# A change to a kernel

A Trainium2 kernel in raw Bass. Each change is traced through the code before it is run; then its result is given, and at the end why.

## The inputs

From the reference program:

~~~python
kernel_name = 'mk_decoder_preln_d1_seqx_r4_6c532a'
~~~

The reference program's inputs, by name, type and shape:

~~~text
x: float32 [16, 128, 512]
ctx_2048: float32 [16, 128, 512]
L0_attn_w_qkv: float32 [512, 1536]
L0_attn_w_proj: float32 [512, 512]
L0_xattn_w: float32 [512]
L0_xattn_u: float32 [512]
L0_ffn_Wg: float32 [8, 512]
L0_ffn_W1: float32 [8, 352, 512]
L0_ffn_W2: float32 [8, 352, 512]
L0_ffn_W3: float32 [8, 512, 352]
~~~

## The kernel

This version passes the check below. Parts that the changes do not touch are left out, as marked.

~~~python
from contextlib import ExitStack
import concourse.bass as bass
from concourse import mybir
F32 = mybir.dt.float32
F32R = mybir.dt.float32r
U32 = mybir.dt.uint32
I32 = mybir.dt.int32
ALU = mybir.AluOpType
ACT = mybir.ActivationFunctionType
AX_X = mybir.AxisListType.X
P = 128
D = 512
KD = D // P
H = 16
HD = D // H
HB = P // HD
NEG = -1e38
EPS = 1e-5
E = 8
FH = 352
KF = 3
W12 = KD * 2 * FH
WE = W12 + KF * D
NS = 40
WH = WE // 2
SCALE = float(HD) ** -0.5
CONSTS = [("ident", P), ("cos", HD), ("sin", HD), ("iota", P), ("tri", P), ("ones", P), ("mask", P),
          ("thr", 15), ("tok", 32), ("spare", 1)]
def wait_prev(eng, sem, n):
    if isinstance(n, int) and n <= 0:
        return
    eng.wait_ge(sem, n)
def decoder(nc, x, ctxT, w_qkv, w_proj, wkv_wu, wgT, w_moe, consts, x3_dram, out):
    B = x.shape[0] // P
    with ExitStack() as ctx:
        def sb(name, shape, dt=F32):
            return ctx.enter_context(nc.sbuf_tensor(name, shape, dt))
        def ps(name, shape):
            return ctx.enter_context(nc.psum_tensor(name, shape, F32))
        def sem(name):
            return ctx.enter_context(nc.semaphore(name))
        t0 = ps("t0", [P, D])
        vp = ps("vp", [P, D])
        qk_ps = ps("qk_ps", [P, 2, D])
        tp = ps("tp", [P, 2, D])
        so = ps("so", [P, 2, D])
        xres = sb("xres", [P, B, D])
        wbig = sb("wbig", [P, 4 * WE], F32R)
        q3 = KD * 3 * D
        wqkv_hi = wbig[:, 0:q3].rearrange("p (k n) -> p k n", k=KD)
        wqkv_lo = wbig[:, q3:2 * q3].rearrange("p (k n) -> p k n", k=KD)
        wproj_hi = wbig[:, 2 * q3:2 * q3 + KD * D].rearrange("p (k n) -> p k n", k=KD)
        wproj_lo = wbig[:, 2 * q3 + KD * D:2 * q3 + 2 * KD * D].rearrange("p (k n) -> p k n", k=KD)
        wexp = wbig[:].rearrange("p (b s n) -> p b s n", b=2, s=2)
        wraw = sb("wraw", [P, WE])
        cst = sb("cst", [P, consts.shape[1]])
        rot = wraw[:, 0:2 * D].rearrange("p (w n) -> p w n", w=2)
        qk = wraw[:, 2 * D:4 * D].rearrange("p (w n) -> p w n", w=2)
        at = {}
        off = 0
# ... lines 61 to 103 left out
        mv3 = sb("mv3", [P, 2])
        bst3 = sb("bst3", [P, 6])
        rstd3 = sb("rstd3", [P, 2])
        eps_c = sb("eps_c", [P, 1])
        hold = sb("hold", [P, 1])
        x3n = sb("x3n", [P, D])
        scratch = sb("scratch", [P, 4 * 2048])
        wqkv_raw = scratch[:, 0:KD * 3 * D].rearrange("p (k n) -> p k n", k=KD)
        wproj_raw = scratch[:, KD * 3 * D:].rearrange("p (k n) -> p k n", k=KD)
        prob = scratch[:, 0:2048].rearrange("p (h n) -> p h n", h=H)
        probT = scratch[:, 2048:4096].rearrange("p (h n) -> p h n", h=H)
        relu = scratch[:, 4096:6144].rearrange("p (s n) -> p s n", s=4)
        ez = scratch[:, 6144:8192].rearrange("p (s n) -> p s n", s=4)
        apq = relu[:, 0:2]
        x3T = relu[:, 2]
        hsb = qT[:].rearrange("p k n -> p (k n)")[:, 0:KF * P]
        gsb = kT[:, 0:FH]
        ea = kk
        names = """const_in w_tab_in wg_in stats1 mean1 lnv1 rstd1_ok xn_ok xnT_ps xhi xlo q_ps k_ps v_ps
        rope_a rope_b rope_c qk_ok ropeq_read ropek_read v_ok qT_ps kT_ps qT_ok kb_ok zero_ok s_ps
        mx_ok nb_ok exp_ok pt_ps pt_ok pv_ps rinv_ok o_ok oT_ps ohi olo proj_ps x1_ok st2 mv2_ok
        ln2 rs2 kn_ok knT_ps kT_ok vT_in ev_ok tab_ok om_ok kk_ok dm_ok rla rlb ea_ok ez_ok p_ok q_ok ap_ok
        nd_ok lnd rd_ok y_ok yT_ps x2_ok st3 mv3_ok ln3 rs3 x3_ok x3_out ones_ok wsplit_act wsplit_dve
        out_done wraw_in wlo_ok whi_ok x2_out spare_out x3T_ps x3T_ok sc_ps sc_ok top_ok oh_ok
        ds_ok e12_ok rk_ps sl_ok sel_ok inv_ps tab_set step m_idg m_xg m_xT m_xhi m_xlo m_gu m_silu m_h m_hT
        m_hhi m_hlo m_y m_yok m_sc held held_x held_y""".split()
        s = {n: sem(n) for n in names}
        x_in = [sem(f"x_in{g}") for g in range(4)]
        wq_in = [sem(f"wq_in{k}") for k in range(KD)]
        wp_in = sem("wp_in")
        groups = [(0, 1), (1, 4), (4, 10), (10, B)]
        block = ctx.enter_context(nc.Block())
        def schedule(eng, body):
            for i in range(5):
                body(i, True, i >= 1, i >= 2, i >= 3, i >= 4)
            with eng.Fori(5, B) as i:
                body(i, True, True, True, True, True)
            for i in range(B, B + 4):
                body(i, False, i < B + 1, i < B + 2, i < B + 3, True)
        def slots(eng, body):
            n = eng.value_load(nslot[0:1, 0:1], min_val=E - 3, max_val=NS - 4) + 3
            for k in range(3):
                body(k, True, k >= 1, k >= 2)
            with eng.Fori(3, n) as k:
                body(k, True, True, True)
            body(n, False, True, True)
            body(n + 1, False, False, True)
        def split_next(eng, k, rest):
            code = eng.value_load(tab[0:1, 1, bass.ds(k - 2, 1)], min_val=8, max_val=8 * E + 7)
            for half in range(2):
                with eng.If((code >> half) & 1 == 1):
                    other = (code >> 2) & 1
                    nxt = code >> 3
                    a = half * WH
                    hi = wexp[:, bass.ds(other, 1), 0, a:a + WH].rearrange("p o n -> p (o n)")
                    lo = wexp[:, bass.ds(other, 1), 1, a:a + WH].rearrange("p o n -> p (o n)")
                    if rest:
                        eng.wait_ge(s["whi_ok"], 2 * nxt + half + 1)
                        nc.vector.tensor_tensor(lo, wraw[:, a:a + WH], hi.bitcast(F32), ALU.subtract).then_inc(s["wlo_ok"], 1)
                    else:
                        if half == 0:
                            wait_prev(eng, s["m_y"], k - 2)
                            eng.wait_ge(s["wraw_in"], 16 * (nxt + 1))
                        nc.scalar.activation(hi, wraw[:, a:a + WH], ACT.Copy).then_inc(s["whi_ok"], 1)
        sel_p = wexp[:, 1].rearrange("p s n -> p (s n)")[:, 0:2 * B * P].rearrange("p (a n) -> p a n", n=P)
        sel_v = wexp[:, 1].rearrange("p s n -> p (s n)")[:, 2 * B * P:2 * B * (P + 3 * NS)].rearrange(
            "p (a v n) -> p a v n", v=3, n=NS)
        pos = [0]
        def tmp(*shape):
            n = 1
            for d in shape:
                n *= d
            a = scratch[:, pos[0]:pos[0] + n]
            pos[0] += n
            if len(shape) == 1:
                return a
            names = "abcd"[:len(shape)]
            return a.rearrange(f"p ({' '.join(names)}) -> p {' '.join(names)}", **dict(zip(names, shape)))
        top8, idx8 = tmp(B, 8), tmp(B, 8).bitcast(U32)
        ds12, e12 = tmp(B), tmp(B)
        idxf, oh = tmp(2, B), tmp(2, B, E)
        picked3 = tmp(B, E)
        picked = picked3.rearrange("p b e -> p (b e)")
        vals = tmp(2 * B, 3)
        @block.gpsimd
        def _(pool):
            def rotate(i, A, Bs, U, C, Ds):
                e = i - 4
                if Ds:
                    pool.wait_ge(s["rd_ok"], e + 1)
                    wait_prev(pool, s["yT_ps"], e)
                    nc.gpsimd.tensor_tensor(yT[:], apq[:, 0, :], rden[:], ALU.mult).then_inc(s["y_ok"], 1)
                if A:
                    for w, read in enumerate(("ropeq_read", "ropek_read")):
                        pool.wait_ge(s["rope_a"], 2 * i + w + 1)
                        pool.wait_ge(s[read], 2 * i + 2)
                        nc.gpsimd.tensor_tensor(qk[:, w, :], qk[:, w, :], rot[:, w, :], ALU.add).then_inc(s["qk_ok"], 1)
            schedule(pool, rotate)
            pool.wait_ge(s["x3_out"], 16 * B)
            pool.wait_ge(s["x2_out"], 16 * B)
            pool.wait_ge(s["spare_out"], 32)
            pool.wait_ge(s["tab_set"], 1)
            nc.gpsimd.memset(holdp[:], 0.0).then_inc(s["held"], 1)
            pool.wait_ge(s["held"], 1)
            def gather():
                nc.gpsimd.indirect_dma_start(xn[:], None, x3_dram, bass.IndirectOffsetOnAxis(ap=idg[:], axis=0)).then_inc(s["m_xg"], 16)
            pool.wait_ge(s["m_idg"], 1)
            gather()
            def carry(c, sem):
                nc.gpsimd.tensor_tensor(holdp[:, c:c + 1], holdp[:, 2:3], holdp[:, 2:3], ALU.add).then_inc(sem, 1)
            def moe(k, X, M1, M2):
                if X:
                    wait_prev(pool, s["held_x"], k)
                    pool.wait_ge(s["m_idg"], k + 2)
                    carry(0, s["held_x"])
                    gather()
                if M2:
                    wait_prev(pool, s["held_y"], k - 2)
                    pool.wait_ge(s["m_yok"], k - 1)
                    carry(1, s["held_y"])
                    nc.gpsimd.indirect_dma_start(out, bass.IndirectOffsetOnAxis(ap=ids_out[:], axis=0), o_sb[:], None,
                                                 compute_op=ALU.add).then_inc(s["m_sc"], 16)
            slots(pool, moe)
            n = pool.value_load(nslot[0:1, 0:1], min_val=E - 3, max_val=NS - 4) + 3
            pool.wait_ge(s["m_sc"], 16 * n)
            pool.wait_ge(s["m_xg"], 16 * (n + 1))
        @block.sync
        def _(sp):
            sp.dma_start(cst[:], consts).then_inc(s["const_in"], 16)
            xv = x.rearrange("(b t) d -> t b d", t=P)
            sp.dma_start(xres[:, 0:1, :], xv[:, 0:1, :]).then_inc(x_in[0], 16)
            for k in range(KD):
                sp.dma_start(wqkv_raw[:, k, :], w_qkv[k * P:(k + 1) * P, :]).then_inc(wq_in[k], 16)
            sp.dma_start(wproj_raw, w_proj.rearrange("(k p) n -> p k n", p=P)).then_inc(wp_in, 16)
            sp.dma_start(wg_sb[:], wgT).then_inc(s["wg_in"], 16)
            sp.dma_start(wu_in[:], wkv_wu).then_inc(s["w_tab_in"], 16)
            for g, (a, b) in enumerate(groups[1:]):
                sp.dma_start(xres[:, a:b, :], xv[:, a:b, :]).then_inc(x_in[g + 1], 16)
            sp.wait_ge(s["zero_ok"], 1)
            sp.dma_start(x3_dram[B * P:B * P + P, :], o_sb[:]).then_inc(s["spare_out"], 16)
            sp.dma_start(out[B * P:B * P + P, :], o_sb[:]).then_inc(s["spare_out"], 16)
            def body(i, A, Bs, U, C, Ds):
                if C:
                    c = i - 3
                    wait_prev(sp, s["ev_ok"], c)
                    sp.dma_start(vT[:].rearrange("p (k t) -> p k t", k=KD), ctxT[bass.ds(c, 1)].rearrange("o p k t -> p (o k) t")).then_inc(s["vT_in"], 16)
                if Ds:
                    e = i - 4
                    sp.wait_ge(s["x2_ok"], e + 1)
                    sp.dma_start(out[bass.ds(e * P, P), :], xres[:, bass.ds(e, 1), :].rearrange("p o n -> p (o n)")).then_inc(s["x2_out"], 16)
                    sp.wait_ge(s["x3_ok"], e + 1)
                    sp.dma_start(x3_dram[bass.ds(e * P, P), :], x3n[:]).then_inc(s["x3_out"], 16)
            schedule(sp, body)
            sp.wait_ge(s["kT_ps"], B)
            for e in range(E):
                wait_prev(sp, s["wlo_ok"], 2 * e)
                sp.dma_start(wraw[:], w_moe[e]).then_inc(s["wraw_in"], 16)
            sp.wait_ge(s["x2_out"], 16 * B)
            sp.wait_ge(s["x3_out"], 16 * B)
        @block.tensor
        def _(pe):
            def three(dst, k, hi, lo, w_hi, w_lo, first, last):
                pe.matmul(dst, hi[:, k, :], w_hi, start=first, stop=False)
                pe.matmul(dst, hi[:, k, :], w_lo, start=False, stop=False)
                return pe.matmul(dst, lo[:, k, :], w_hi, start=False, stop=last)
            def turn(dst, src):
                for k in range(KD):
                    mm = pe.transpose(dst[:, k * P:(k + 1) * P], src[:, k * P:(k + 1) * P], idm)
                return mm
            def project(dst, hi, lo, w_hi, w_lo, a):
                for k in range(KD):
                    mm = three(dst, k, hi, lo, w_hi[:, k, a:a + D], w_lo[:, k, a:a + D], k == 0, k == KD - 1)
                return mm
            pe.wait_ge(s["const_in"], 16)
            def body(i, A, Bs, U, C, Ds):
                t, u, c, e = i - 1, i - 2, i - 3, i - 4
                def score(j):
                    pe.matmul(so[:, j % 2, :], qT[:, j, :], kblk[:, j].rearrange("p r n -> p (r n)"),
                              start=True, stop=True).then_inc(s["s_ps"], 1)
                def turn_prob(j):
                    pe.wait_ge(s["exp_ok"], 4 * t + j + 1)
                    for r in range(HB):
                        mm = pe.transpose(tp[:, j % 2, r * P:(r + 1) * P], prob[:, HB * j + r, :], idm)
                    mm.then_inc(s["pt_ps"], 1)
                def pv(j):
                    for r in range(HB):
                        h = HB * j + r
                        a = (h % 8) * (HD + 1)
                        mm = pe.matmul(so[:, h // 8, a:a + HD + 1], probT[:, h, :], vext[:, h, :], start=True, stop=True)
                    mm.then_inc(s["pv_ps"], 1)
                if C:
                    pe.wait_ge(s["kn_ok"], c + 1)
                    if isinstance(i, int) and i <= 4:
                        pe.wait_ge(s["xlo"], i)
                    else:
                        pe.wait_ge(s["sc_ok"], e)
                    turn(t0[:], kn).then_inc(s["knT_ps"], 1)
                if Bs:
# ... lines 302 to 305 left out
                if Bs:
                    if isinstance(i, int) and i <= 2:
                        wait_prev(pe, s["v_ok"], t)
                    else:
                        pe.wait_ge(s["x1_ok"], i - 2)
                    project(vp[:], xnT_hi, xnT_lo, wqkv_hi, wqkv_lo, 2 * D).then_inc(s["v_ps"], 1)
                if A:
                    pe.wait_ge(s["xn_ok"], i + 1)
                    if C:
                        pe.wait_ge(s["kT_ok"], c + 1)
                    else:
                        wait_prev(pe, s["xlo"], i)
                    turn(t0[:], xn).then_inc(s["xnT_ps"], 1)
# ... lines 319 to 324 left out
                if U:
                    pe.wait_ge(s["o_ok"], 2 * u + 2)
                    if Bs:
                        pe.wait_ge(s["v_ok"], t + 1)
                    else:
                        pe.wait_ge(s["x1_ok"], u)
                    turn(vp[:], o_sb).then_inc(s["oT_ps"], 1)
                if A:
                    if isinstance(i, int) and i == 0:
                        pe.wait_ge(s["wsplit_dve"], KD)
                        pe.wait_ge(s["wsplit_act"], KD)
# ... lines 336 to 346 left out
                if Ds:
# ... lines 348 to 350 left out
                    elif C:
                        pe.wait_ge(s["kT_ok"], c + 1)
                    else:
                        pe.wait_ge(s["sc_ok"], e)
                    turn(t0[:], yT).then_inc(s["yT_ps"], 1)
                if U:
                    if isinstance(i, int) and i == 2:
                        pe.wait_ge(s["wsplit_dve"], KD + 1)
                        pe.wait_ge(s["wsplit_act"], KD + 1)
# ... lines 360 to 364 left out
                for k in range(KD):
                    if A:
                        mm = three(qk_ps[:, 1, :], k, xnT_hi, xnT_lo, wqkv_hi[:, k, D:2 * D], wqkv_lo[:, k, D:2 * D],
                                   k == 0, k == KD - 1)
                        if k == KD - 1:
                            mm.then_inc(s["k_ps"], 1)
                    if Bs and k < 2:
                        if k == 0:
                            pe.wait_ge(s["exp_ok"], 4 * t + 3)
# ... lines 374 to 380 left out
                if Ds:
                    pe.wait_ge(s["x3_ok"], e + 1)
                    turn(t0[:], x3n).then_inc(s["x3T_ps"], 1)
                if Bs:
                    pe.wait_ge(s["pt_ok"], 4 * t + 3)
                    pv(2)
                if Ds:
                    if isinstance(i, int) and i == 4:
                        pe.wait_ge(s["wg_in"], 16)
                    pe.wait_ge(s["x3T_ok"], e + 1)
                    for k in range(KD):
                        mm = pe.matmul(t0[:, 0:E], x3T[:, k * P:(k + 1) * P], wg_sb[:, k, :], start=k == 0, stop=k == KD - 1)
                    mm.then_inc(s["sc_ps"], 1)
                if Bs:
                    pe.wait_ge(s["pt_ok"], 4 * t + 4)
                    pv(3)
            schedule(pe, body)
            pe.wait_ge(s["oh_ok"], 3)
            pe.matmul(t0[:, 0:P], at["tri"], picked, start=True, stop=True)
            pe.matmul(t0[:, P:2 * P], at["ones"], picked, start=True, stop=True).then_inc(s["rk_ps"], 1)
            pe.wait_ge(s["sel_ok"], 2)
            for a in range(2 * B):
                mm = pe.matmul(vp[:, 0:3 * NS], sel_p[:, a, :], sel_v[:, a].rearrange("p v n -> p (v n)"),
                               start=a == 0, stop=a == 2 * B - 1)
            mm.then_inc(s["inv_ps"], 1)
            pe.wait_ge(s["tab_set"], 1)
            def moe(k, X, M1, M2):
                if M1 or M2:
                    code = pe.value_load(tab[0:1, 0, bass.ds(k - 1, 1)], min_val=2, max_val=2 * E + 3)
                    par2 = code & 1
                    need = code >> 1
                    par1 = (need + 1) & 1
                if M2:
                    pe.wait_ge(s["m_h"], k - 1)
                    wait_prev(pe, s["m_hlo"], k - 2)
                    for f in range(KF):
                        n = min(P, FH - f * P)
                        mm = pe.transpose(vp[0:n, f * P:(f + 1) * P], hsb[:, f * P:f * P + n], idm)
                    mm.then_inc(s["m_hT"], 1)
                if X:
                    pe.wait_ge(s["m_xg"], 16 * (k + 1))
                    wait_prev(pe, s["m_xlo"], k)
                    turn(t0[:], xn).then_inc(s["m_xT"], 1)
                if M1:
                    pe.wait_ge(s["wlo_ok"], 2 * need)
                    pe.wait_ge(s["m_xlo"], k)
                    wait_prev(pe, s["m_h"], k - 1)
                    for g in range(2):
                        for f in range(KD):
                            a = f * 2 * FH + g * FH
                            w_hi = wexp[:, bass.ds(par1, 1), 0, a:a + FH].rearrange("p o n -> p (o n)")
                            w_lo = wexp[:, bass.ds(par1, 1), 1, a:a + FH].rearrange("p o n -> p (o n)")
                            mm = three(qk_ps[:, g, 0:FH], f, xnT_hi, xnT_lo, w_hi, w_lo, f == 0, f == KD - 1)
                    mm.then_inc(s["m_gu"], 1)
                if M2:
                    pe.wait_ge(s["m_hlo"], k - 1)
                    wait_prev(pe, s["m_yok"], k - 2)
                    for f in range(KF):
                        n = min(P, FH - f * P)
                        a = W12 + f * D
                        w_hi = wexp[0:n, bass.ds(par2, 1), 0, a:a + D].rearrange("p o n -> p (o n)")
                        w_lo = wexp[0:n, bass.ds(par2, 1), 1, a:a + D].rearrange("p o n -> p (o n)")
                        mm = three(tp[:, 0, :], f, oT_hi[0:n], oT_lo[0:n], w_hi, w_lo, f == 0, f == KF - 1)
                    mm.then_inc(s["m_y"], 1)
            slots(pe, moe)
        @block.scalar
        def _(act):
            nc.scalar.preload_act_table_set("natural_log_exp_and_others")
            for k in range(KD):
                act.wait_ge(wq_in[k], 16)
                nc.scalar.activation(wqkv_hi[:, k, :], wqkv_raw[:, k, :], ACT.Copy).then_inc(s["wsplit_act"], 1)
            act.wait_ge(wp_in, 16)
            nc.scalar.activation(wproj_hi, wproj_raw, ACT.Copy).then_inc(s["wsplit_act"], 1)
            for g, (a, b) in enumerate(groups):
                act.wait_ge(s["mean1"], b)
# ... lines 456 to 458 left out
            def body(i, A, Bs, U, C, Ds):
                t, u, c, e = i - 1, i - 2, i - 3, i - 4
                def exps(j):
                    act.wait_ge(s["nb_ok"], 4 * t + j + 1)
                    wait_prev(act, s["pt_ps"], 4 * t + j - 3 if not isinstance(t, int) or t > 0 else 0)
                    for r in range(HB):
                        h = HB * j + r
                        a = nc.scalar.activation(prob[:, h, :], so[:, j % 2, r * P:(r + 1) * P], ACT.Exp,
                                                 bias=nb[:, h:h + 1], scale=SCALE)
                    a.then_inc(s["exp_ok"], 1)
                def take_prob(j):
                    act.wait_ge(s["pt_ps"], 4 * t + j + 1)
                    wait_prev(act, s["pv_ps"], 4 * t if not isinstance(t, int) or t > 0 else 0)
                    nc.scalar.activation(probT[:, HB * j:HB * j + HB, :].rearrange("p h n -> p (h n)"),
                                         tp[:, j % 2, :], ACT.Copy).then_inc(s["pt_ok"], 1)
                if C:
                    act.wait_ge(s["knT_ps"], c + 1)
                    wait_prev(act, s["kk_ok"], c)
                    nc.scalar.activation(kT[:], t0[:], ACT.Copy).then_inc(s["kT_ok"], 1)
                if Bs:
                    act.wait_ge(s["kT_ps"], t + 1)
                    if isinstance(i, int) and i == 1:
                        act.wait_ge(s["zero_ok"], 1)
                    for r in range(HB):
                        nc.scalar.activation(kblk[HD * r:HD * r + HD, :, r, :],
                                             tp[HD * r:HD * r + HD, 1, :].rearrange("p (k n) -> p k n", k=KD),
                                             ACT.Copy).then_inc(s["kb_ok"], 1)
                if Bs:
                    act.wait_ge(s["v_ps"], t + 1)
                    wait_prev(act, s["pv_ps"], 4 * t)
                    nc.scalar.activation(vext[:, :, 0:HD], vp[:].rearrange("p (h d) -> p h d", h=H),
                                         ACT.Copy).then_inc(s["v_ok"], 1)
                if A:
                    act.wait_ge(s["xnT_ps"], i + 1)
                    wait_prev(act, s["v_ps"], i)
                    nc.scalar.activation(xnT_hi[:].rearrange("p k n -> p (k n)"), t0[:], ACT.Copy).then_inc(s["xhi"], 1)
                if C:
                    act.wait_ge(s["dm_ok"], c + 1)
# ... lines 497 to 502 left out
                if U:
                    act.wait_ge(s["oT_ps"], u + 1)
                    wait_prev(act, s["proj_ps"], u)
                    nc.scalar.activation(oT_hi[:].rearrange("p k n -> p (k n)"), vp[:], ACT.Copy).then_inc(s["ohi"], 1)
                if C:
                    wait_prev(act, s["sc_ps"], c - 1)
                    nc.scalar.activation(relu[:, 2:4, :], kk[:], ACT.Relu).then_inc(s["rlb"], 1)
                if Bs:
# ... lines 511 to 531 left out
                    act.wait_ge(s["mv2_ok"], u + 1)
                    nc.scalar.activation(rstd2[:, 0:1], mv2[:, 1:2], ACT.Ln, bias=eps_c[:, 0:1]).then_inc(s["ln2"], 1)
                    act.wait_ge(s["ln2"], u + 1)
                    nc.scalar.activation(rstd2[:, 1:2], rstd2[:, 0:1], ACT.Exp, scale=-0.5).then_inc(s["rs2"], 1)
                if Bs:
                    take_prob(2)
                if Bs:
                    take_prob(3)
                if Ds:
                    act.wait_ge(s["x3T_ps"], e + 1)
                    wait_prev(act, s["sc_ps"], e)
                    if C:
                        act.wait_ge(s["ez_ok"], c + 1)
                    nc.scalar.activation(x3T, t0[:], ACT.Copy).then_inc(s["x3T_ok"], 1)
                if C:
                    act.wait_ge(s["nd_ok"], c + 1)
                    wait_prev(act, s["y_ok"], c)
                    nc.scalar.activation(rden[:], apq[:, 1, :], ACT.Ln).then_inc(s["lnd"], 1)
                    act.wait_ge(s["lnd"], c + 1)
                    nc.scalar.activation(rden[:], rden[:], ACT.Exp, scale=-1.0).then_inc(s["rd_ok"], 1)
            schedule(act, body)
            act.wait_ge(s["ds_ok"], 1)
            nc.scalar.activation(e12, ds12, ACT.Exp).then_inc(s["e12_ok"], 1)
            act.wait_ge(s["wraw_in"], 16)
            nc.scalar.activation(wexp[:, 0, 0, :], wraw[:], ACT.Copy).then_inc(s["whi_ok"], 2)
            act.wait_ge(s["tab_set"], 1)
            def moe(k, X, M1, M2):
                if M2:
                    act.wait_ge(s["m_hT"], k - 1)
                    wait_prev(act, s["m_y"], k - 2)
                    nc.scalar.activation(oT_hi[:, 0:KF, :].rearrange("p k n -> p (k n)"), vp[:, 0:KF * P],
                                         ACT.Copy).then_inc(s["m_hhi"], 1)
                    split_next(act, k, False)
                if M1:
                    act.wait_ge(s["m_gu"], k)
                    wait_prev(act, s["m_h"], k - 1)
                    nc.scalar.activation(gsb, qk_ps[:, 0, 0:FH], ACT.Silu).then_inc(s["m_silu"], 1)
                if X:
                    act.wait_ge(s["m_xT"], k + 1)
                    wait_prev(act, s["m_gu"], k)
                    nc.scalar.activation(xnT_hi[:].rearrange("p k n -> p (k n)"), t0[:], ACT.Copy).then_inc(s["m_xhi"], 1)
            slots(act, moe)
        @block.vector
        def _(dve):
            v = nc.vector
            v.memset(eps_c[:], EPS)
            for tile in (kblk, omax, pq, o_sb):
                v.memset(tile[:], 0.0)
            v.memset(vext[:, :, HD:HD + 1], 1.0).then_inc(s["zero_ok"], 1)
            dve.wait_ge(s["zero_ok"], 1)
            for g, (lo, hi) in enumerate(groups):
                dve.wait_ge(x_in[g], 16)
                for b in range(lo, hi):
                    v.bn_stats(bst[:, b, :], xres[:, b, :]).then_inc(s["stats1"], 1)
                    dve.wait_ge(s["stats1"], b + 1)
                    v.bn_aggr(mv1[:, b, :], bst[:, b, :]).then_inc(s["mean1"], 1)
                if g == 0:
                    for k in range(KD):
                        dve.wait_ge(s["wsplit_act"], k + 1)
                        v.tensor_tensor(wqkv_lo[:, k, :], wqkv_raw[:, k, :], wqkv_hi[:, k, :].bitcast(F32),
                                        ALU.subtract).then_inc(s["wsplit_dve"], 1)
                    dve.wait_ge(s["wsplit_act"], KD + 1)
                    v.tensor_tensor(wproj_lo, wproj_raw, wproj_hi.bitcast(F32),
                                    ALU.subtract).then_inc(s["wsplit_dve"], 1)
            dve.wait_ge(s["w_tab_in"], 16)
            v.tensor_copy(wtab[:, 0], wu_in[:, 0, :].rearrange("p (k o) -> p k o", o=1).broadcast_to([P, KD, P])).then_inc(s["tab_ok"], 1)
# ... lines 598 to 603 left out
            def normalise(dst, src, mean, rstd):
                return v.tensor_scalar(dst, src, mean, rstd, ALU.subtract, ALU.mult)
            def body(i, A, Bs, U, C, Ds):
                t, u, c, e = i - 1, i - 2, i - 3, i - 4
                def maxes(j):
                    dve.wait_ge(s["s_ps"], 4 * t + j + 1)
                    v.tensor_reduce(mx[:, HB * j:HB * j + HB], so[:, j % 2, :].rearrange("p (r n) -> p r n", r=HB),
                                    AX_X, ALU.max).then_inc(s["mx_ok"], 1)
                    dve.wait_ge(s["mx_ok"], 4 * t + j + 1)
                    v.tensor_scalar(nb[:, HB * j:HB * j + HB], mx[:, HB * j:HB * j + HB], -SCALE, None,
                                    ALU.mult).then_inc(s["nb_ok"], 1)
                def rope(w, ready, read):
                    dve.wait_ge(s[ready], i + 1)
                    wait_prev(dve, s["qk_ok"], 2 * i)
                    src = qk_ps[:, w, :].rearrange("p (h d) -> p h d", h=H)
                    cosb = cos_sb.rearrange("p (o d) -> p o d", o=1).broadcast_to([P, H, HD])
                    v.tensor_tensor(rot[:, w, :].rearrange("p (h d) -> p h d", h=H), src, cosb,
                                    ALU.mult).then_inc(s["rope_a"], 1)
                    s4 = qk_ps[:, w, :].rearrange("p (h d two) -> p h d two", h=H, two=2)
                    d4 = qk[:, w, :].rearrange("p (h d two) -> p h d two", h=H, two=2)
                    for a in range(2):
                        sn = sin_sb.rearrange("p (o d two) -> p o d two", o=1, two=2)[:, :, :, a].broadcast_to([P, H, HD // 2])
                        v.tensor_tensor(d4[:, :, :, a], s4[:, :, :, 1 - a], sn, ALU.mult).then_inc(s[read], 1)
                if A:
# ... lines 628 to 631 left out
                    wait_prev(dve, s["xnT_ps"], i)
                    normalise(xn[:], xres[:, bass.ds(i, 1), :].rearrange("p o n -> p (o n)"), mv1[:, bass.ds(i, 1), 0], rstd1[:, bass.ds(i, 1)]).then_inc(s["xn_ok"], 1)
                if Bs:
                    dve.wait_ge(s["qT_ps"], t + 1)
                    v.tensor_copy(qT[:].rearrange("p k n -> p (k n)"), tp[:, 0, :]).then_inc(s["qT_ok"], 1)
                if C:
                    dve.wait_ge(s["kT_ok"], c + 1)
                    v.tensor_tensor_scan(omax[:, 1:], wtab[:, 0].rearrange("p k n -> p (k n)"), kT[:], 0.0, ALU.add, ALU.max).then_inc(s["om_ok"], 1)
                    v.tensor_tensor(kk[:], kT[:].rearrange("p (o n) -> p o n", o=1).broadcast_to([P, 2, D]),
                                    wtab[:].rearrange("p a k n -> p a (k n)"), ALU.subtract).then_inc(s["kk_ok"], 1)
                    dve.wait_ge(s["om_ok"], c + 1)
                    dve.wait_ge(s["kk_ok"], c + 1)
                    v.tensor_tensor(kk[:], omax[:, 0:D].rearrange("p (o n) -> p o n", o=1).broadcast_to([P, 2, D]),
                                    kk[:], ALU.subtract).then_inc(s["dm_ok"], 1)
                if A:
                    dve.wait_ge(s["xhi"], i + 1)
                    v.tensor_tensor(xnT_lo[:].rearrange("p k n -> p (k n)"), t0[:],
                                    xnT_hi[:].rearrange("p k n -> p (k n)").bitcast(F32), ALU.subtract).then_inc(s["xlo"], 1)
                if Bs:
                    maxes(0)
# ... lines 652 to 654 left out
                if U:
                    dve.wait_ge(s["ohi"], u + 1)
                    v.tensor_tensor(oT_lo[:].rearrange("p k n -> p (k n)"), vp[:],
                                    oT_hi[:].rearrange("p k n -> p (k n)").bitcast(F32), ALU.subtract).then_inc(s["olo"], 1)
                if Bs:
                    maxes(2)
                    maxes(3)
                if Ds:
                    xr = xres[:, bass.ds(e, 1), :].rearrange("p o n -> p (o n)")
                    dve.wait_ge(s["yT_ps"], e + 1)
                    v.tensor_tensor(xr, xr, t0[:], ALU.add).then_inc(s["x2_ok"], 1)
# ... lines 666 to 677 left out
                if U:
                    xu = xres[:, bass.ds(u, 1), :].rearrange("p o n -> p (o n)")
                    dve.wait_ge(s["proj_ps"], u + 1)
                    v.tensor_tensor(xu, xu, vp[:], ALU.add).then_inc(s["x1_ok"], 1)
# ... lines 682 to 710 left out
                if Ds:
                    dve.wait_ge(s["sc_ps"], e + 1)
                    v.tensor_scalar(sc_all[:, bass.ds(e, 1), :].rearrange("p o n -> p (o n)"), t0[:, 0:E], 0.0, None,
                                    ALU.add).then_inc(s["sc_ok"], 1)
                if Bs:
                    for half in range(2):
                        dve.wait_ge(s["pv_ps"], 4 * t + 2 * half + 2)
                        ov = so[:, half, 0:8 * (HD + 1)].rearrange("p (h d) -> p h d", h=8)
                        v.reciprocal(rinv[:, 8 * half:8 * half + 8], ov[:, :, HD]).then_inc(s["rinv_ok"], 1)
                        dve.wait_ge(s["rinv_ok"], 2 * t + half + 1)
                        wait_prev(dve, s["oT_ps"], t)
                        if isinstance(i, int) and i == 1:
                            dve.wait_ge(s["spare_out"], 32)
                        v.tensor_tensor(o_sb[:, half * D // 2:(half + 1) * D // 2].rearrange("p (h d) -> p h d", h=8),
                                        ov[:, :, 0:HD],
                                        rinv[:, 8 * half:8 * half + 8].rearrange("p (h o) -> p h o", o=1).broadcast_to([P, 8, HD]),
                                        ALU.mult).then_inc(s["o_ok"], 1)
            schedule(dve, body)
            nstep = [0]
            def then(ins):
                nstep[0] += 1
                ins.then_inc(s["step"], 1)
                dve.wait_ge(s["step"], nstep[0])
            dve.wait_ge(s["sc_ok"], B)
            for b in range(B):
                v.max(top8[:, b, :], sc_all[:, b, :]).then_inc(s["top_ok"], 1)
            for b in range(B):
                dve.wait_ge(s["top_ok"], b + 1)
                v.max_index(idx8[:, b, :], top8[:, b, :], sc_all[:, b, :]).then_inc(s["step"], 1)
            nstep[0] += B
            dve.wait_ge(s["top_ok"], B)
            v.tensor_tensor(ds12, top8[:, :, 1], top8[:, :, 0], ALU.subtract).then_inc(s["ds_ok"], 1)
            dve.wait_ge(s["step"], nstep[0])
            then(v.tensor_copy(idxf, idx8[:, :, 0:2].rearrange("p b k -> p k b")))
            expert = at["iota"][:, 0:E].rearrange("p (o e) -> p o e", o=1)
            dve.wait_ge(s["const_in"], 16)
            for a in range(2):
                v.tensor_tensor(oh[:, a], expert.broadcast_to([P, B, E]),
                                idxf[:, a].rearrange("p (b o) -> p b o", o=1).broadcast_to([P, B, E]), ALU.is_equal).then_inc(s["oh_ok"], 1)
            dve.wait_ge(s["oh_ok"], 2)
            v.tensor_tensor(picked3, oh[:, 0], oh[:, 1], ALU.add).then_inc(s["oh_ok"], 1)
            dve.wait_ge(s["e12_ok"], 1)
            den, pk = tmp(B), tmp(2, B)
# ... lines 754 to 760 left out
            v.tensor_copy(vals[:, :, 1], phi[:].bitcast(F32))
            then(v.tensor_tensor(vals[:, :, 2], pkf, phi[:].bitcast(F32), ALU.subtract))
            dve.wait_ge(s["rk_ps"], 1)
            tot, cum, cmp, cnt, last, first = tmp(E, B), tmp(E, B), tmp(E, B - 1), tmp(E), tmp(E), tmp(E)
# ... lines 765 to 771 left out
            then(v.tensor_tensor_scan(last, at["ones"][:, 0:E], cnt, 0.0, ALU.mult, ALU.add))
            then(v.tensor_tensor(first, last, cnt, ALU.subtract))
            then(v.tensor_tensor(cum, cum, tot, ALU.subtract))
            then(v.tensor_scalar(first, first, float(P), None, ALU.mult))
            then(v.tensor_tensor(cum, cum, first.rearrange("p (e o) -> p e o", o=1).broadcast_to([P, E, B]), ALU.add))
# ... lines 777 to 798 left out
            then(v.tensor_tensor(sc, at["iota"][:, 0:NS].rearrange("p (n o) -> p n o", o=1).broadcast_to([P, NS, E]),
                                 last.rearrange("p (o e) -> p o e", o=1).broadcast_to([P, NS, E]), ALU.is_ge))
            then(v.tensor_reduce(es, sc, AX_X, ALU.add))
            v.memset(prev[:, 0:1], 1.0)
            v.memset(prev[:, NS:NS + 1], 1.0)
            then(v.tensor_tensor(prev[:, 1:NS], es[:, 1:NS], es[:, 0:NS - 1], ALU.subtract))
            half2, more, odd, own = tmp(NS), tmp(NS), tmp(NS), tmp(NS)
            v.tensor_copy(tab[:, 0, :], es)
            v.memset(half2[:, 0:1], 0.0)
            then(v.tensor_tensor(half2[:, 1:NS], prev[:, 0:NS - 1], prev[:, 1:NS], ALU.is_gt))
            then(v.tensor_tensor(more, prev[:, 0:NS], prev[:, 1:NS + 1], ALU.mult))
            then(v.tensor_tensor(half2, half2, more, ALU.add))
            then(v.scalar_tensor_tensor(out=half2, in0=half2, scalar=2.0, in1=prev[:, 0:NS], op0=ALU.mult, op1=ALU.add))
            then(v.scalar_tensor_tensor(out=half2, in0=es, scalar=E - 1.0, in1=half2, op0=ALU.is_lt, op1=ALU.mult))
            then(v.tensor_scalar(tab[:, 1, :], tab[:, 0, :], 1, None, ALU.bitwise_and))
            then(v.tensor_copy(odd, tab[:, 1, :]))
            then(v.scalar_tensor_tensor(out=own, in0=es, scalar=8.0, in1=half2, op0=ALU.mult, op1=ALU.add))
            then(v.tensor_scalar(own, own, 12.0, None, ALU.add))
            then(v.scalar_tensor_tensor(out=tab[:, 1, :], in0=odd, scalar=-4.0, in1=own, op0=ALU.mult, op1=ALU.add))
            v.tensor_scalar(tab[:, 0, 0:1], es[:, 0:1], 2.0, 2.0, ALU.mult, ALU.add)
            then(v.tensor_scalar(own, es, 2.0, 2.0, ALU.mult, ALU.add))
            then(v.tensor_tensor(tab[:, 0, 1:NS], odd[:, 0:NS - 1], own[:, 1:NS], ALU.add))
            v.tensor_scalar(nslot[:, 0:1], last[:, E - 1:E], -3.0, None, ALU.add)
            dve.wait_ge(s["whi_ok"], 2)
            v.tensor_tensor(wexp[:, 0, 1, :], wraw[:], wexp[:, 0, 0, :].bitcast(F32), ALU.subtract).then_inc(s["wlo_ok"], 2)
            dve.wait_ge(s["inv_ps"], 1)
            inv, pad = tmp(3, NS), tmp(NS)
            then(v.tensor_copy(inv, vp[:, 0:3 * NS].rearrange("p (v n) -> p v n", v=3)))
            v.tensor_tensor(w_sb[:], inv[:, 1], inv[:, 2], ALU.add)
            then(v.tensor_scalar(pad, inv[:, 0], 0.0, at["spare"], ALU.is_equal, ALU.mult))
            then(v.scalar_tensor_tensor(out=ids_sb[:], in0=inv[:, 0], scalar=-1.0, in1=pad, op0=ALU.add, op1=ALU.add))
            v.tensor_copy(idg[:], ids_sb[:, 0:1]).then_inc(s["m_idg"], 1)
            v.memset(hold[:], 0.0).then_inc(s["tab_set"], 1)
            dve.wait_ge(s["tab_set"], 1)
            def moe(k, X, M1, M2):
                if X:
                    dve.wait_ge(s["m_xT"], k + 1)
                    v.tensor_scalar(idg[:], ids_sb[:, bass.ds(k + 1, 1)], 0.0, None, ALU.add).then_inc(s["m_idg"], 1)
                if M2:
                    dve.wait_ge(s["m_hhi"], k - 1)
                    v.tensor_tensor(oT_lo[:, 0:KF, :].rearrange("p k n -> p (k n)"), vp[:, 0:KF * P],
                                    oT_hi[:, 0:KF, :].rearrange("p k n -> p (k n)").bitcast(F32), ALU.subtract).then_inc(s["m_hlo"], 1)
                    split_next(dve, k, True)
                if M1:
                    dve.wait_ge(s["m_silu"], k)
                    wait_prev(dve, s["m_hT"], k - 1)
                    v.tensor_tensor(hsb[:, 0:FH], qk_ps[:, 1, 0:FH], gsb, ALU.mult).then_inc(s["m_h"], 1)
                if X:
                    dve.wait_ge(s["m_xhi"], k + 1)
                    v.tensor_tensor(xnT_lo[:].rearrange("p k n -> p (k n)"), t0[:],
                                    xnT_hi[:].rearrange("p k n -> p (k n)").bitcast(F32), ALU.subtract).then_inc(s["m_xlo"], 1)
                if M2:
                    dve.wait_ge(s["m_y"], k - 1)
                    wait_prev(dve, s["m_sc"], 16 * (k - 2))
                    v.tensor_scalar(ids_out[:], ids_sb[:, bass.ds(k - 2, 1)], 0.0, None, ALU.add)
                    v.tensor_scalar(o_sb[:], tp[:, 0, :], w_sb[:, bass.ds(k - 2, 1)], None, ALU.mult).then_inc(s["m_yok"], 1)
            slots(dve, moe)
def kernel(**inputs):
    import numpy as np
    import concourse.bacc as bacc
    from concourse.bass_utils import run_bass_kernel_spmd
    f32 = np.float32
    T, DM, HW = 128, 512, 32
    a = {n: np.ascontiguousarray(v) for n, v in inputs.items()}
    NB = a["x"].shape[0]
# ... lines 864 to 867 left out
    NE, FF, KB = a["L0_ffn_W1"].shape[0], a["L0_ffn_W1"].shape[1], DM // 128
# ... lines 869 to 878 left out
    consts = {
        "ident": np.eye(128), "cos": np.repeat(np.cos(angle), 2, axis=-1), "sin": sin, "iota": col(row),
        "tri": np.triu(np.ones((128, 128)), 1), "ones": np.ones((128, 128)),
        "mask": col(np.tile(np.arange(NB) > 0, NE)), "thr": col(128 * np.arange(1, NB)),
        "tok": row[:, None] + 1 + 128 * np.tile(np.arange(NB), 2)[None, :], "spare": NB * T + 1 + row[:, None],
    }
    arrays = {
# ... lines 886 to 889 left out
        "wgT": np.ascontiguousarray(a["L0_ffn_Wg"].reshape(NE, KB, 128).transpose(2, 1, 0)),
        "w_moe": moe,
        "consts": np.concatenate([consts[n].astype(f32) for n, _ in CONSTS], axis=1),
    }
    nc = bacc.Bacc("TRN2", target_bir_lowering=False, num_devices=1)
    args = [nc.dram_tensor(n, v.shape, mybir.dt.from_np(v.dtype), kind="ExternalInput").ap() for n, v in arrays.items()]
    x3 = nc.dram_tensor("x3n_rows", (NB * T + 128, DM), F32).ap()
    out = nc.dram_tensor("y_out", (NB * T + 128, DM), F32, kind="ExternalOutput").ap()
# ... lines 898 to 901 left out
~~~

## The check

Each version is built for the chip and then run in the instruction-level simulator with its race detector on. The run must end, and the outputs must be finite and agree with the reference within bounds. A version can fail by a data race, a semaphore race, a deadlock, NaN or inf, wrong values, a read of memory that it has not written, or a refusal by the build. The simulator fills memory that was never written with NaN and refuses most reads of bytes that still belong to an earlier tile.

## Change 1, to the kernel above

~~~diff
--- before.py
+++ after.py
@@ -22,7 +22,7 @@
 W12 = KD * 2 * FH
 WE = W12 + KF * D
 NS = 40
-WH = WE // 2
+WQ = WE // 4
 SCALE = float(HD) ** -0.5
 CONSTS = [("ident", P), ("cos", HD), ("sin", HD), ("iota", P), ("tri", P), ("ones", P), ("mask", P),
           ("thr", 15), ("tok", 32), ("spare", 1)]
@@ -154,17 +154,19 @@
                 with eng.If((code >> half) & 1 == 1):
                     other = (code >> 2) & 1
                     nxt = code >> 3
-                    a = half * WH
-                    hi = wexp[:, bass.ds(other, 1), 0, a:a + WH].rearrange("p o n -> p (o n)")
-                    lo = wexp[:, bass.ds(other, 1), 1, a:a + WH].rearrange("p o n -> p (o n)")
-                    if rest:
-                        eng.wait_ge(s["whi_ok"], 2 * nxt + half + 1)
-                        nc.vector.tensor_tensor(lo, wraw[:, a:a + WH], hi.bitcast(F32), ALU.subtract).then_inc(s["wlo_ok"], 1)
-                    else:
-                        if half == 0:
-                            wait_prev(eng, s["m_y"], k - 2)
-                            eng.wait_ge(s["wraw_in"], 16 * (nxt + 1))
-                        nc.scalar.activation(hi, wraw[:, a:a + WH], ACT.Copy).then_inc(s["whi_ok"], 1)
+                    if not rest and half == 0:
+                        wait_prev(eng, s["m_y"], k - 2)
+                    if not rest:
+                        eng.wait_ge(s["wraw_in"], 32 * nxt + 16 * half + 16)
+                    for q in (2 * half, 2 * half + 1):
+                        a = q * WQ
+                        hi = wexp[:, bass.ds(other, 1), 0, a:a + WQ].rearrange("p o n -> p (o n)")
+                        lo = wexp[:, bass.ds(other, 1), 1, a:a + WQ].rearrange("p o n -> p (o n)")
+                        if rest:
+                            eng.wait_ge(s["whi_ok"], 4 * nxt + q + 1)
+                            nc.vector.tensor_tensor(lo, wraw[:, a:a + WQ], hi.bitcast(F32), ALU.subtract).then_inc(s["wlo_ok"], 1)
+                        else:
+                            nc.scalar.activation(hi, wraw[:, a:a + WQ], ACT.Copy).then_inc(s["whi_ok"], 1)
         sel_p = wexp[:, 1].rearrange("p s n -> p (s n)")[:, 0:2 * B * P].rearrange("p (a n) -> p a n", n=P)
         sel_v = wexp[:, 1].rearrange("p s n -> p (s n)")[:, 2 * B * P:2 * B * (P + 3 * NS)].rearrange(
             "p (a v n) -> p a v n", v=3, n=NS)
@@ -215,6 +217,7 @@
                 if X:
                     wait_prev(pool, s["held_x"], k)
                     pool.wait_ge(s["m_idg"], k + 2)
+                    pool.wait_ge(s["m_xT"], k + 1)
                     carry(0, s["held_x"])
                     gather()
                 if M2:
@@ -256,8 +259,11 @@
             schedule(sp, body)
             sp.wait_ge(s["kT_ps"], B)
             for e in range(E):
-                wait_prev(sp, s["wlo_ok"], 2 * e)
-                sp.dma_start(wraw[:], w_moe[e]).then_inc(s["wraw_in"], 16)
+                for half in range(2):
+                    if e > 0:
+                        sp.wait_ge(s["wlo_ok"], 4 * (e - 1) + 2 * half + 2)
+                    a = 2 * half * WQ
+                    sp.dma_start(wraw[:, a:a + 2 * WQ], w_moe[e][:, a:a + 2 * WQ]).then_inc(s["wraw_in"], 16)
             sp.wait_ge(s["x2_out"], 16 * B)
             sp.wait_ge(s["x3_out"], 16 * B)
         @block.tensor
@@ -422,7 +428,7 @@
                     wait_prev(pe, s["m_xlo"], k)
                     turn(t0[:], xn).then_inc(s["m_xT"], 1)
                 if M1:
-                    pe.wait_ge(s["wlo_ok"], 2 * need)
+                    pe.wait_ge(s["wlo_ok"], 4 * need)
                     pe.wait_ge(s["m_xlo"], k)
                     wait_prev(pe, s["m_h"], k - 1)
                     for g in range(2):
@@ -552,8 +558,8 @@
             schedule(act, body)
             act.wait_ge(s["ds_ok"], 1)
             nc.scalar.activation(e12, ds12, ACT.Exp).then_inc(s["e12_ok"], 1)
-            act.wait_ge(s["wraw_in"], 16)
-            nc.scalar.activation(wexp[:, 0, 0, :], wraw[:], ACT.Copy).then_inc(s["whi_ok"], 2)
+            act.wait_ge(s["wraw_in"], 32)
+            nc.scalar.activation(wexp[:, 0, 0, :], wraw[:], ACT.Copy).then_inc(s["whi_ok"], 4)
             act.wait_ge(s["tab_set"], 1)
             def moe(k, X, M1, M2):
                 if M2:
@@ -819,8 +825,8 @@
             then(v.tensor_scalar(own, es, 2.0, 2.0, ALU.mult, ALU.add))
             then(v.tensor_tensor(tab[:, 0, 1:NS], odd[:, 0:NS - 1], own[:, 1:NS], ALU.add))
             v.tensor_scalar(nslot[:, 0:1], last[:, E - 1:E], -3.0, None, ALU.add)
-            dve.wait_ge(s["whi_ok"], 2)
-            v.tensor_tensor(wexp[:, 0, 1, :], wraw[:], wexp[:, 0, 0, :].bitcast(F32), ALU.subtract).then_inc(s["wlo_ok"], 2)
+            dve.wait_ge(s["whi_ok"], 4)
+            v.tensor_tensor(wexp[:, 0, 1, :], wraw[:], wexp[:, 0, 0, :].bitcast(F32), ALU.subtract).then_inc(s["wlo_ok"], 4)
             dve.wait_ge(s["inv_ps"], 1)
             inv, pad = tmp(3, NS), tmp(NS)
             then(v.tensor_copy(inv, vp[:, 0:3 * NS].rearrange("p (v n) -> p v n", v=3)))
@@ -832,7 +838,7 @@
             dve.wait_ge(s["tab_set"], 1)
             def moe(k, X, M1, M2):
                 if X:
-                    dve.wait_ge(s["m_xT"], k + 1)
+                    dve.wait_ge(s["m_xg"], 16 * (k + 1))
                     v.tensor_scalar(idg[:], ids_sb[:, bass.ds(k + 1, 1)], 0.0, None, ALU.add).then_inc(s["m_idg"], 1)
                 if M2:
                     dve.wait_ge(s["m_hhi"], k - 1)
~~~

### Trace

1. Hunks in order.
   - `WH` becomes `WQ = WE // 4`.
   - `split_next` works on quarters `q` of `wraw` and `wexp`. It waits on `wraw_in` at `32 * nxt + 16 * half + 16` and on `whi_ok` at `4 * nxt + q + 1`.
   - The pool `moe` gains a wait on `m_xT` before `carry` and `gather`.
   - SP loads `wraw` as two half DMAs per expert, both on `wraw_in`, gated by `wlo_ok`.
   - PE waits for `4 * need`.
   - The first-expert split on ACT waits for 32 and adds 4 to `whi_ok`. The DVE one waits for 4 and adds 4 to `wlo_ok`.
   - DVE's `idg` write waits on `m_xg` instead of `m_xT`.

2. Sizes. `W12` = 4·2·352 = 2816 and `KF * D` = 1536, so `WE` = 4352 and `WQ` = 1088. Quarters start at 0, 1088, 2176 and 3264, and the last ends at 4352. The two DMAs cover 0..2176 and 2176..4352. There is no gap, no overlap and no added space. The operand kinds are unchanged: an fp32 source and an F32R destination for the ACT copy, and SBUF inputs for the subtract. The body of `slots` still passes integers or loop registers, and `4 * nxt` is the same sort of register expression as `2 * nxt`.

3. Do the `whi_ok` and `wlo_ok` counts agree? Expert 0 gives 4 to each. Expert 1 gives 5, 6, 7, 8. DVE for nxt = 1, q = 0 waits for 5, and for q = 3 it waits for 8. Expert 7, q = 3 waits for 32, which is the total of 8·4. PE waits for `4 * need`: expert 0 has need 1 and waits for 4, and expert 7 waits for 32. ACT alone raises `whi_ok` and DVE alone raises `wlo_ok`, each on a FIFO queue, so these values name unique instructions.

4. Can a DMA overwrite a half of `wraw` still being read? For e = 1, half 0 waits for `wlo_ok` 2 and half 1 for 4; the expert 0 subtract adds 4 on completion, so both pass together once all of `wraw` has been read. For e = 2, half 0 waits for 6 (quarters 0 and 1 of expert 1 subtracted) and half 1 for 8. For e = 7 they are 26 and 28. Each subtract follows its ACT copy through `whi_ok`, so both readers of the half are finished. The write-after-read side is closed by `sp.wait_ge(s["wlo_ok"], 4 * (e - 1) + 2 * half + 2)`.

5. Could the split cause a cycle? SP for expert e needs subtracts of e-1; ACT for e needs the DMAs of e; DVE for e needs ACT. When a slot code sets only bit 1, half 0 was set at an earlier slot, where `m_y` was already waited for. ACT's wait for half 1 of expert e needs SP's half 1 DMA, which depends only on expert e-1. No edge points back, so no deadlock arises here.

6. Hunk on `idg`. Gather k reads `idg` and writes `xn`. DVE now waits for `m_xg` at 16(k+1), so that gather has fully landed before `idg` is rewritten and `m_idg` becomes k+2. The pool issues gather k+1 only after `m_idg` k+2 and also `m_xT` k+1, so PE has finished reading `xn`. The old transitive order through DVE is replaced by the new pool wait. With k = 0: DVE waits for 16, the pool waits for `m_idg` 2 and `m_xT` 1. Is `m_xg` ever raised by two gathers in flight? Gather k+1 is issued after DVE passed 16(k+1) through `m_idg`, and after PE passed it through `m_xT`, so one is in flight at a time and both waits are clean. `holdp` is ordered by `held_x` as before.

7. Does the `wraw_in` wait identify the half it needs? Expert 0: the two DMAs go out with no wait between them, and ACT waits for 32, the complete total. That is sound, because DMA 3 cannot be issued until the expert 0 subtract, which follows this wait.

8. Expert 1: the subtract of expert 0 takes `wlo_ok` from 0 to 4 in one increment. SP's waits for 2 and for 4 are both then met, so the loads of 0..2176 and 2176..4352 are issued back to back, nothing making the second wait for the first. `wraw_in` stands at 32. ACT, at nxt = 1, half = 0, executes `eng.wait_ge(s["wraw_in"], 32 * nxt + 16 * half + 16)`, which is 48. The Trainium skill's page on DMA bandwidth and descriptors says that each DMA's increment of 16 is made up of separate engines' +1 writes, that completion is not FIFO per issuing engine, and that two DMAs in flight on one semaphore can fill each other's count. So 48 can be reached by, say, 10 increments from half 0 and 6 from half 1.

9. Is there another line that orders them? ACT's wait on `m_y` at k-2 concerns the `wexp` buffer, not these loads. SP's half 1 wait on `wlo_ok` 4 is already satisfied and does not involve `wraw_in`. For nxt = 1, half = 1, the wait is for 64, the total, and is sound; the half 0 wait is not. Nothing printed forces half 1's issue after ACT has passed 48.

10. A middle expert, e = 4: half 0 waits for `wlo_ok` 14 and half 1 for 16. If ACT and DVE have finished both halves of expert 3 before the loads land, both are again in flight while ACT's next half 0 wait is for 144. The last expert has the same shape at 240. So the ambiguity recurs, but expert 1 meets it first, and there both issue conditions open on a single increment.

11. What follows from passing early: ACT's copy of quarter 0 could read `wraw` while the half 0 load still writes it, a data race derived from the ambiguous wait. Before the change one full DMA per expert was in flight, because the next load needed all the previous subtracts; that one-in-flight property is what the split removes. Elsewhere the kernel uses a separate semaphore per concurrent load (`wq_in[k]`, `x_in[g]`) or waits for the total.

12. Weighing. The counts, addresses, `idg` handoff and write-after-read edges hold. The fault is ACT's wait for 48 on `wraw_in`, which increments of either half load of expert 1 can meet. It does not depend on timing of compute, since both loads are released by one increment. The forecast is a semaphore race, with a data race on `wraw` as the neighbouring way the same fault could be reported.

Verdict before the run: it fails with a semaphore race (chance of passing: 7 in 100).

### Result

The version failed with a semaphore race.

~~~text
SemaphoreRace: Activation (I-2752) waits for semaphore $176 wraw_in >= 48, which can be met by SP (I-316) (incremented it to 48) and also by SP (I-318) (incremented it to 64): on hardware the wait may pass after either.
~~~

## Trying a fix

Step 8 found this fault: Activation's `wraw_in >= 48` is the wait for expert 1's half 0, SP (I-316) is that half's load, and SP (I-318), reaching 64, is half 1's. Each half needs its own semaphore; ordering the loads instead would undo their overlap.

~~~diff
--- before.py
+++ after.py
@@ -132,4 +132,5 @@
         wq_in = [sem(f"wq_in{k}") for k in range(KD)]
         wp_in = sem("wp_in")
+        wr_in = [s["wraw_in"], sem("wraw_in1")]
         groups = [(0, 1), (1, 4), (4, 10), (10, B)]
         block = ctx.enter_context(nc.Block())
@@ -158,5 +159,5 @@
                         wait_prev(eng, s["m_y"], k - 2)
                     if not rest:
-                        eng.wait_ge(s["wraw_in"], 32 * nxt + 16 * half + 16)
+                        eng.wait_ge(wr_in[half], 16 * (nxt + 1))
                     for q in (2 * half, 2 * half + 1):
                         a = q * WQ
@@ -264,5 +265,5 @@
                         sp.wait_ge(s["wlo_ok"], 4 * (e - 1) + 2 * half + 2)
                     a = 2 * half * WQ
-                    sp.dma_start(wraw[:, a:a + 2 * WQ], w_moe[e][:, a:a + 2 * WQ]).then_inc(s["wraw_in"], 16)
+                    sp.dma_start(wraw[:, a:a + 2 * WQ], w_moe[e][:, a:a + 2 * WQ]).then_inc(wr_in[half], 16)
             sp.wait_ge(s["x2_out"], 16 * B)
             sp.wait_ge(s["x3_out"], 16 * B)
@@ -559,5 +560,6 @@
             act.wait_ge(s["ds_ok"], 1)
             nc.scalar.activation(e12, ds12, ACT.Exp).then_inc(s["e12_ok"], 1)
-            act.wait_ge(s["wraw_in"], 32)
+            act.wait_ge(wr_in[0], 16)
+            act.wait_ge(wr_in[1], 16)
             nc.scalar.activation(wexp[:, 0, 0, :], wraw[:], ACT.Copy).then_inc(s["whi_ok"], 4)
             act.wait_ge(s["tab_set"], 1)
~~~

Each semaphore now counts one load per expert. The next load of the same half waits for both subtracts of that half, which follow ACT's wait for `16 * (nxt + 1)`, so one load per semaphore is in flight. Expert 0 waits for 16 on both. One semaphore is added, about 122 in this block against the 256 on the core, of which some are reserved. The remaining risk is a fault elsewhere that the first message hid; the `idg` handoff recounts clean. Chance of passing: 90 in 100.

The patched version passed the check.

The pass confirms that a semaphore per half removes the report and that the `idg` handoff is accepted along with it, though no run tested that hunk alone. The patched version was not run on a chip. It cures the fault and adds no order between the two loads of an expert. The change stays whole at the price of one semaphore, and no printed line shows another place to mend.

## Why change 1 failed

By the Trainium skill's page on DMA bandwidth and descriptors, two DMAs in flight on one semaphore can fill each other's count. Where DMAs share a semaphore, an uncounted increment is safe only when ordered after the wait, or after the counted ones. A chip could copy stale `wraw`; that harm was not run. Before the change, one DMA per expert, gated by `wait_prev(sp, s["wlo_ok"], 2 * e)`, protected these lines.

The trace in hindsight. The forecast was right. Step 8 decided it, and step 9's search for a line that orders the second load after ACT's half 0 wait holds. Recounted, the targets 48, 64, 144 and 240 and the `wlo_ok` gates 2/4, 6/8, 14/16 and 26/28 agree with the code.

One claim is false: step 9 calls the wait for 64 sound. SP's load of half 0 of expert 2 needs only `wlo_ok` 6, which DVE can reach before ACT has passed 64, and its increments go to the same `wraw_in`. So 64 can also be met before half 1 of expert 1 has landed. The message does not name that wait, and the separate semaphores cure it too.

Step 5 rests on the slot table, part of whose construction is left out. The data race of step 11 was not run as a separate report. The patched version keeps the quarter counts, so the checker accepts those; it settles nothing about the chip.

To carry over. When one DMA is split into several that share a semaphore, check each wait on it, a wait for the combined total included. Every increment that the wait does not count must be ordered after the wait, or after the increments that it counts. Where a later DMA is ordered after neither, give each in-flight part its own semaphore, or add one of those orders.
